# A change to a kernel

A Trainium2 kernel in raw Bass. Each change is traced through the code before it is run; then its result is given, and at the end why.

## The inputs

The reference program's inputs, by name, type and shape:

~~~text
L0_attn_x: float32 [2, 2048, 256]
L0_attn_qkv_w: float32 [768, 256]
L0_attn_qkv_b: float32 [768]
L0_attn_out_w: float32 [256, 256]
L0_attn_out_b: float32 [256]
L0_ffn_router_w0: float32 [256, 32]
L0_ffn_wg0: float32 [32, 256, 128]
L0_ffn_wu0: float32 [32, 256, 128]
L0_ffn_wd0: float32 [32, 128, 256]
L0_ffn_router_w1: float32 [256, 32]
L0_ffn_wg1: float32 [32, 256, 128]
L0_ffn_wu1: float32 [32, 256, 128]
L0_ffn_wd1: float32 [32, 128, 256]
L1_attn_Wq: float32 [256, 256]
L1_attn_Wk: float32 [256, 256]
L1_attn_Wv: float32 [256, 256]
L1_attn_Wb: float32 [256, 16]
L1_attn_Wg: float32 [256, 16]
L1_attn_Wo: float32 [256, 256]
L1_attn_bo: float32 [256]
L1_attn_ln1_g: float32 [256]
L1_attn_ln1_b: float32 [256]
L1_attn_ln2_g: float32 [256]
L1_attn_ln2_b: float32 [256]
L1_attn_w1: float32 [256, 1024]
L1_attn_b1: float32 [1024]
L1_attn_w2: float32 [1024, 256]
L1_attn_b2: float32 [256]
L1_ffn_norm_g: float32 [256]
L1_ffn_norm_b: float32 [256]
L1_ffn_slot_g: float32 [256]
L1_ffn_slot_b: float32 [256]
L1_ffn_scale: float32 [1]
L1_ffn_slot_embeds: float32 [16, 64, 256]
L1_ffn_Wg: float32 [16, 256, 512]
L1_ffn_bg: float32 [16, 512]
L1_ffn_Wu: float32 [16, 256, 512]
L1_ffn_bu: float32 [16, 512]
L1_ffn_Wd: float32 [16, 512, 256]
L1_ffn_bd: float32 [16, 256]
~~~

## The kernel

This version passes the check below. Parts that the changes do not touch are left out, as marked.

~~~python
from contextlib import ExitStack
import numpy as np
import concourse.bass as bass
from concourse import mybir
F32 = mybir.dt.float32
BF16 = mybir.dt.bfloat16
I32 = mybir.dt.int32
U32 = mybir.dt.uint32
ALU = mybir.AluOpType
ACT = mybir.ActivationFunctionType
X = mybir.AxisListType.X
P = 128
D = 256
KD = D // P
B = 2
S = 2048
T = B * S
NT = T // P
# ... lines 19 to 23 left out
    def __init__(self, sem, per=1, ahead=2):
        self.sem, self.per, self.ahead = sem, per, ahead
# ... lines 26 to 29 left out
    def before(self, t, back=None):
        back = self.ahead if back is None else back
        return t * self.per + (self.ahead - back + 1) * self.per
class Transfers:
    def __init__(self, sems, per=1, soft=False):
        self.sems, self.per, self.primed, self.ring = sems, per, 0 if soft else 32, len(sems)
# ... lines 36 to 50 left out
def staged(eng, n, *stages, first=0, unroll=2, alone=None):
    lag = len(stages) - 1 if alone is None else alone
    def peeled(r):
        for s, stage in enumerate(stages):
            if 0 <= r - s < n:
                stage(first + r - s, (r - s) % unroll)
    passes = (n - lag) // unroll
    for r in range(lag):
        peeled(r)
    with eng.Fori(0, passes) as i:
        for r in range(lag, lag + unroll):
            for s, stage in enumerate(stages):
                stage(i * unroll + (first + r - s), (r - s) % unroll)
    for r in range(lag + unroll * passes, n + len(stages) - 1):
        peeled(r)
class Semaphores:
    def __init__(self, nc, lasting):
        self.nc, self.lasting, self.ctx, self.taken = nc, lasting, ExitStack(), []
# ... lines 69 to 72 left out
    def take(self, name, soft=False):
        if soft:
            return self.lasting.enter_context(self.nc.semaphore(name))
        self.taken.append(self.ctx.enter_context(self.nc.semaphore(name)))
        return self.taken[-1]
    def clear(self):
        with self.nc.Block() as block:
            @block.sync
            def _(sp):
                for sem in self.taken:
                    sp.sem_clear(sem)
        self.ctx.close()
        self.taken = []
class Phase:
    def __init__(self, nc, name, sems):
        self.nc, self.name, self.sems, self.ctx = nc, name, sems, ExitStack()
# ... lines 89 to 93 left out
    def sb(self, name, shape, dt=F32):
        return self.ctx.enter_context(self.nc.sbuf_tensor(f"{self.name}_{name}", shape, dt))
    def ps(self, name, shape, dt=F32):
        return self.ctx.enter_context(self.nc.psum_tensor(f"{self.name}_{name}", shape, dt))
    def sem(self, name, soft=False):
        return self.sems.take(f"{self.name}_{name}", soft)
    def steps(self, name, per=1, ahead=2):
        return Steps(self.sem(name), per, ahead)
    def transfers(self, name, per=1, soft=False, ring=2):
        return Transfers([self.sem(f"{name}{p}", soft) for p in range(ring)], per, soft)
    def block(self):
        return self.ctx.enter_context(self.nc.Block())
def row_broadcast(vec, parts=P):
    return vec.rearrange("(a n) -> a n", a=1).to_broadcast([parts, vec.shape[0]])
# ... lines 108 to 117 left out
GT = 4
# ... lines 119 to 146 left out
def phase_qkv(nc, sems, x, qkv_w, qkv_b, rope, qk_sb, v_sb, ident):
# ... lines 148 to 151 left out
    N = NT // GT
    PAIRS = 3
    BN = 2 * GT + 1
    with Phase(nc, "qkv", sems) as ph:
# ... lines 156 to 175 left out
        consts_in = ph.sem("consts_in")
# ... lines 177 to 191 left out
        def _(sp):
            def load(t):
# ... lines 194 to 198 left out
            sp.dma_start(bias[:, :], row_broadcast(qkv_b)).then_inc(consts_in, 16)
            sp.dma_start(rope_sb[:, :, :, :], rope).then_inc(consts_in, 16)
# ... lines 201 to 207 left out
        def _(v):
# ... lines 209 to 254 left out
            v.wait_ge(consts_in, 32)
# ... lines 256 to 358 left out
def phase_attention(nc, sems, qk_sb, v_sb, out_sb, ident, ident_bf, zeros, slots_x, slots_y, zeroed):
# ... lines 360 to 371 left out
    RING = 2
# ... lines 373 to 798 left out
E = 32
# ... lines 800 to 805 left out
def phase_route(nc, sems, x, o_sb, out_w, out_b, routers, x1_sb, xn_sb, lg_sb, top_val, top_idx, ident,
                w_gu, first_experts, w_landed):
    N = NT // GT
    with Phase(nc, "route", sems) as ph:
# ... lines 810 to 830 left out
        consts_in = ph.sem("consts_in")
# ... lines 832 to 850 left out
        def _(sp):
            x_landed.prime(sp)
            sp.dma_start(w_in[:, :, :], out_w.rearrange("(c p) d -> p c d", p=P)).then_inc(consts_in, 16)
            sp.dma_start(bias[:, 0, :], row_broadcast(out_b)).then_inc(consts_in, 16)
            for g, r in enumerate(routers):
                sp.dma_start(r_w[:, :, g * E:(g + 1) * E], r.rearrange("(k p) e -> p k e", p=P)).then_inc(consts_in, 16)
            def load(t, p):
# ... lines 858 to 863 left out
        def _(pool):
# ... lines 865 to 868 left out
            pool.wait_ge(consts_in, 16 * (2 + G))
# ... lines 870 to 877 left out
        def _(pe):
            for s in (w_turned, o_turned, projected, xn_turned, routed):
                s.prime(pe)
            pe.wait_ge(consts_in, 16 * (2 + G))
# ... lines 882 to 940 left out
        def _(v):
# ... lines 942 to 950 left out
            def top(t, p):
# ... lines 952 to 956 left out
                for i in range(GT):
                    for g in range(G):
                        v.max(val8[:, i, g, :], ps_l[p][:, i, g * E:(g + 1) * E]).then_inc(topped.sem, 1)
                v.wait_ge(topped.sem, topped.at(t, 1 + G * GT))
                hold(v, gate)
                for i in range(GT):
                    for g in range(G):
                        v.max_index(idx8[:, i, g, :], val8[:, i, g, :], ps_l[p][:, i, g * E:(g + 1) * E]).then_inc(topped.sem, 1)
# ... lines 965 to 971 left out
def phase_slots(nc, sems, lg_sb, top_val, top_idx, weight, pos, tile_expert, xn_sb, slots_x, scattered):
    TE = SLOT_TILES + 1
    with Phase(nc, "slots", sems) as ph:
# ... lines 975 to 979 left out
        before = ph.sb("before", [P, NT + 1, GE], BF16)
# ... lines 981 to 1100 left out
        def _(pe):
# ... lines 1102 to 1105 left out
            for i, ps in enumerate(ps_w):
# ... lines 1107 to 1112 left out
        def _(pool):
            pool.iota(iota_e[:, :], pattern=[[1, E]], base=0, channel_multiplier=0,
# ... lines 1115 to 1132 left out
def zero_slots(nc, sp, zeros, slots_x, slots_y, zeroed):
    rows = slots_x.shape[0]
    view = slots_x.rearrange("(n p r) c -> n p (r c)", p=P, r=2)
    for n in range(rows // (2 * P)):
# ... lines 1137 to 1139 left out
        sp.dma_start(slots_y[end - P:end, :], zeros[:, 0:D]).then_inc(zeroed, 16)
ZEROINGS = G * (SLOTS + P) // (2 * P) + G
def load_gate_up(sp, w_gu, wg, wu, landed):
    for k in range(KD):
# ... lines 1144 to 1149 stand in the diff
                  slots_x, slots_y, tile_expert, x1_sb, weight, ident):
    N = SLOT_TILES
    base = g * (SLOTS + P)
    with Phase(nc, f"experts{g}", sems) as ph:
# ... lines 1154 to 1164 left out
        if g:
            back = ph.sb("back", [P, BACKS, D])
            back_landed = [ph.sem(f"back_landed{i}", soft=True) for i in range(BACKS)]
            back_scaled = ph.sem("back_scaled")
            back_added = ph.sem("back_added")
        chunk_landed = [ph.sem(f"chunk_landed{c}") for c in range(E // CHUNK if g else 0)]
# ... lines 1171 to 1183 left out
        def _(sp):
# ... lines 1185 to 1189 left out
            def load_chunk(c):
                own = slice(c * CHUNK, (c + 1) * CHUNK)
                for k in range(KD):
                    for i, w in enumerate((wg, wu)):
                        sp.dma_start(w_gu[:, k, own, i, :],
                                     w[own, k * P:(k + 1) * P, :].rearrange("e p h -> p e h")).then_inc(chunk_landed[c], 16)
            sp.wait_ge(scattered[g], 16 * SCATTERS)
            def load(t, p):
                sp.wait_ge(turned.sem, turned.at(t * GT - GT - 1))
# ... lines 1199 to 1206 stand in the diff
                hold(sp, gate)
                sp.dma_start(slots_y[bass.ds(t * GP + base, GP), :].rearrange("(n q) c -> q n c", q=P),
# ... lines 1209 to 1215 stand in the diff
        def _(pool):
            if g == 0:
                scatter_tokens(pool, 0, SCATTERS_EARLY, SCATTERS, xn_sb, pos, slots_x, scattered[0])
                pool.wait_ge(h_t_ready.sem, h_t_ready.at(LOOPS_RUNNING))
# ... lines 1220 to 1246 left out
        def _(pe):
# ... lines 1248 to 1252 left out
            def expert(t):
                return pe.value_load(tile_expert[0:1, g, bass.ds(t, 1)], min_val=0, max_val=E - 1)
# ... lines 1255 to 1259 left out
            def gate_up(t, p):
                e = expert(t)
                if g and isinstance(t, int) and t < E and t % CHUNK == 0:
                    pe.wait_ge(chunk_landed[t // CHUNK], 16 * 2 * KD)
# ... lines 1264 to 1280 left out
        def _(act):
# ... lines 1282 to 1289 left out
            def idle(t, p):
# ... lines 1291 to 1309 left out
def phase_combine(nc, sems, x1_sb, z_sb, weight, pos, slots_y, w_qkv, w_bg, ln_g, ln_b, proj, ident):
    HALVES = ((0, 512), (512, PW))
    N = NT // GT
    NY = TOPK
    with Phase(nc, "comb", sems) as ph:
        w_in = ph.sb("w_in", [P, KD, PW])
        w_s = ph.sb("w_s", [P, KD, PW])
        g_col = ph.sb("g_col", [P, KD])
        b_col = ph.sb("b_col", [P, KD])
# ... lines 1319 to 1340 left out
        consts_in = ph.sem("consts_in")
# ... lines 1342 to 1363 left out
        def _(sp):
            stored.prime(sp)
            for i, w in enumerate(w_qkv):
                sp.dma_start(w_in[:, :, i * D:(i + 1) * D], w.rearrange("(k p) c -> p k c", p=P)).then_inc(consts_in, 16)
            for i, w in enumerate(w_bg):
                sp.dma_start(w_in[:, :, 3 * D + i * H:3 * D + (i + 1) * H], w.rearrange("(k p) c -> p k c", p=P)).then_inc(consts_in, 16)
            with nc.allow_non_contiguous_dma("two short columns"):
                sp.dma_start(g_col[:, :], ln_g.rearrange("(k p) -> p k", p=P)).then_inc(consts_in, 16)
                sp.dma_start(b_col[:, :], ln_b.rearrange("(k p) -> p k", p=P)).then_inc(consts_in, 16)
            def store(t, p):
# ... lines 1374 to 1377 left out
                sp.dma_start(proj[bass.ds(t * GP, GP), :].rearrange("(n q) c -> q n c", q=P), pr[:, p, :, :]).then_inc(stored.sems[p], 32)
# ... lines 1379 to 1405 left out
        def _(v):
            for s in (added, norm_z, norm_h, proj_kept, k_done):
                s.prime(v)
            v.wait_ge(consts_in, 16 * 7)
            for k in range(KD):
                v.tensor_scalar(w_s[:, k, :], w_in[:, k, :], g_col[:, k:k + 1], None, ALU.mult).then_inc(scaled, 1)
                v.tensor_copy(b_wide[:, k, :], b_col[:, k:k + 1].to_broadcast([P, P])).then_inc(scaled, 1)
# ... lines 1413 to 1517 left out
        def _(act):
# ... lines 1519 to 1528 left out
            def keep_h(t, p):
# ... lines 1530 to 1535 left out
                nc.scalar.copy(flat(z_sb[:, t * GT:(t + 1) * GT, :]), flat(z[:, p, :, :])).then_inc(kept.sem, 1)
# ... lines 1537 to 1556 left out
CL = 16
NC = T // CL
NCB = S // CL
# ... lines 1560 to 1562 left out
def phase_gram(nc, sems, proj, gram, factors, decay, gains, halves, ident):
    HC = P // 32
    with Phase(nc, "gram", sems) as ph:
# ... lines 1566 to 1580 left out
        landed = ph.transfers("landed")
# ... lines 1582 to 1595 left out
        def idle(t, p):
            pass
        @block.sync
        def _(sp):
            for s in (landed, stored):
                s.prime(sp)
            for b in range(B):
                sp.dma_start(bg[:, b, :, :], proj[b * S:(b + 1) * S, 3 * D:PW].rearrange("(n t) c -> n t c", t=CL)).then_inc(bg_in, 16)
            def load(t, p):
                sp.wait_ge(turned.sem, turned.before(t))
                hold(sp, gate)
                sp.dma_start(qk_in[:, p, :], proj[bass.ds(t * P, P), 0:2 * D]).then_inc(landed.sems[p], 32)
            def store(t, p):
# ... lines 1609 to 1664 left out
        def _(pe):
            for s in (turned, grams):
                s.prime(pe)
            def turn(t, p):
                pe.wait_ge(landed.sems[p], landed.at(t, p))
# ... lines 1670 to 1691 left out
        def _(act):
            kept.prime(act)
            act.wait_ge(set_up, 3)
            def keep(t, p):
# ... lines 1696 to 1698 left out
                for e in range(2):
                    nc.scalar.activation(rhs[:, p, :, :, e, :].rearrange("q x c i -> q x c i"),
                                         ps_t[p][:, :, :].rearrange("q x (c i) -> q x c i", i=32),
                                         ACT.Copy, scale=halves[:, e:e + 1]).then_inc(kept.sem, 1)
            staged(act, NT, keep)
        @block.vector
        def _(v):
# ... lines 1706 to 1709 left out
            for e in range(2):
                v.tensor_reduce(halves[:, e:e + 1], by_block[:, e:CPT:2], X, ALU.add).then_inc(set_up, 1)
            v.wait_ge(set_up, 3)
            def select(t, p):
                v.wait_ge(stored.sems[p], stored.before(t, p))
                for pair in range(2):
                    got = ps_g[pair][:, :, 0:256].rearrange("q r (x i) -> q r x i", i=32)
                    v.wait_ge(grams.sem, grams.at(t, pair + 1))
                    v.tensor_scalar(tmp[:, pair], got[:, :, :, 0:CL], halves[:, 0:1], None, ALU.mult).then_inc(halved.sem, 1)
# ... lines 1719 to 1725 left out
def phase_lanes(nc, sems, gram, decay, gains, t_p):
    ROUNDS = 2 * B
    with Phase(nc, "lanes", sems) as ph:
# ... lines 1729 to 1732 left out
        landed = ph.transfers("landed")
# ... lines 1734 to 1737 left out
        def rows(x, r):
            return x[r // 2 * S:(r // 2 + 1) * S]
        @block.sync
        def _(sp):
            for s in (landed, stored):
                s.prime(sp)
            def load(r):
                p = r % 2
                sp.wait_ge(sums.sem, sums.before(r))
                sp.dma_start(g_in[:, p].rearrange("q t r a x -> q t (r a x)"),
                             rows(gram, r).rearrange("(n t) c -> n t c", t=CL)[:, :, p * 2 * LW:(p + 1) * 2 * LW]).then_inc(landed.sems[p], 32)
            def store(r):
# ... lines 1750 to 1763 left out
        def _(v):
# ... lines 1765 to 1771 left out
            for r in range(ROUNDS):
                p = r % 2
                v.wait_ge(landed.sems[p], landed.at(r, p))
# ... lines 1775 to 1792 left out
def phase_mix(nc, sems, proj, t_p, factors, halves, w_q, gam_col, u_o, k_end, ident):
    LOADS = 4
    HALF = H // 2
    with Phase(nc, "mix", sems) as ph:
# ... lines 1797 to 1817 left out
        landed = ph.transfers("landed", 3, ring=LOADS)
# ... lines 1819 to 1831 left out
        def idle(t, p):
# ... lines 1833 to 1837 left out
        def _(sp):
            for s in (landed, stored):
                s.prime(sp)
            with nc.allow_non_contiguous_dma("the decay at each chunk's end"):
                sp.dma_start(ends[:, :, :], factors.rearrange("(i n t) a h -> n i t a h", i=B, t=CL)[:, :, CL - 1, 0, :]).then_inc(ends_in, 16)
            def load(t, p):
# ... lines 1844 to 1851 left out
                sp.dma_start(pr[:, p, :], proj[bass.ds(t * P, P), :]).then_inc(landed.sems[p], 32)
                sp.dma_start(tp_in[:, p].rearrange("q x t -> q (x t)"),
                             t_p[bass.ds(t * P, P)].rearrange("n a r x -> n (a r x)")).then_inc(landed.sems[p], 32)
                sp.dma_start(fac_in[:, p].rearrange("q a h -> q (a h)"),
                             factors[bass.ds(t * P, P)].rearrange("n a h -> n (a h)")).then_inc(landed.sems[p], 32)
            def store(t, p):
# ... lines 1858 to 1865 left out
                sp.dma_start(k_end[bass.ds(t * P, P), :], k_out[:, p].rearrange("q h d -> q (h d)")).then_inc(stored.sems[p], 32)
# ... lines 1867 to 1870 left out
        def _(pool):
# ... lines 1872 to 1879 left out
            def scale_kv(t, p):
                beta = pr[:, p, 3 * D:3 * D + H]
                pool.wait_ge(landed.sems[p], landed.at(t, p))
# ... lines 1883 to 1898 left out
        def _(pe):
# ... lines 1900 to 1929 left out
            def turn(t, p):
                pe.wait_ge(y_kept.sem, y_kept.at(t, 1))
                pe.wait_ge(w_q_kept.sem, w_q_kept.before(t))
                for half in range(KD):
                    for i, a in enumerate((0, 2)):
# ... lines 1935 to 1937 left out
            staged(pe, NT, first, second, turn)
        @block.scalar
        def _(act):
            for s in (wide_t, wide_p, x_kept, w_q_kept):
                s.prime(act)
            def widen(p, places, done):
                for e in range(2):
                    nc.scalar.activation(wide[:, p % 2, places, e, :], tp_in[:, p, places, :], ACT.Copy, scale=halves[:, e:e + 1]).then_inc(done.sem, 1)
            def widen_t(t, p):
                act.wait_ge(landed.sems[p], landed.at(t, p))
# ... lines 1948 to 1957 left out
            def keep_w_q(t, p):
                act.wait_ge(turned.sem, turned.at(t))
                hold(act, gate)
                for half in range(KD):
                    nc.scalar.copy(w_q[:, half, bass.ds(t * CPT, CPT), :, :],
                                   ps_t[p % 2][:, half * 2 * P:(half + 1) * 2 * P].rearrange("q (a n t) -> q n a t", a=2, t=CL)).then_inc(w_q_kept.sem, 1)
            staged(act, NT, widen_t, idle, keep_x, idle, keep_w_q, unroll=LOADS)
            act.wait_ge(ends_turned, 1)
            nc.scalar.copy(gam_col[:, :, :].rearrange("q a (i n) -> q i a n", i=B),
# ... lines 1967 to 1969 left out
        def _(v):
# ... lines 1971 to 1976 left out
            def keep_y(t, p):
                got = ps_y[p % 2].rearrange("q (h a d) -> q h a d", a=2, d=HD)
                v.wait_ge(seconds.sem, seconds.at(t))
                v.wait_ge(qk_scaled.sem, qk_scaled.at(t, 1))
                v.wait_ge(turned.sem, turned.before(t))
                v.tensor_tensor(nat[:, p % 2, 2, :, :], got[:, :, 0, :], q_gam[:, p % 2, :, :], ALU.subtract).then_inc(y_kept.sem, 1)
# ... lines 1983 to 1989 stand in the diff
        w = ph.sb("w", [P, 2, SETS, CB, 2 * CL])
        fade = ph.sb("fade", [P, 2, SETS, CB, 32])
        eye = ph.sb("eye", [P, 32])
        own_half = ph.sb("own_half", [P, 2, HD])
# ... lines 1994 to 2011 left out
        def idle(t, p):
            pass
        @block.sync
        def _(sp):
# ... lines 2016 to 2018 left out
            def load(t, p):
# ... lines 2020 to 2022 left out
                for s in range(SETS):
                    b, half = divmod(s, KD)
                    sp.dma_start(k_in[32 * s:32 * s + CL, p, :, :],
                                 k_end.rearrange("(n t) x -> n t x", t=CL)[bass.ds(t * CB + b * NCB, CB)][:, :, half * P:(half + 1) * P].rearrange("n t x -> t n x")).then_inc(k_landed.sems[p], 32)
            def store(t, p):
# ... lines 2028 to 2030 left out
                for s in range(SETS):
                    b, half = divmod(s, KD)
                    sp.dma_start(o_dram.rearrange("(n t) x -> n t x", t=CL)[bass.ds(t * CB + b * NCB, CB)][:, :, half * P:(half + 1) * P].rearrange("n t x -> t n x"),
                                 u[32 * s + CL:32 * s + 2 * CL, p, :, :]).then_inc(stored.sems[p], 32)
            staged(sp, N, load, store)
# ... lines 2036 to 2038 left out
        def _(act):
            u_landed.prime(act)
            def load(t, p):
# ... lines 2042 to 2044 left out
                for s in range(SETS):
                    b, half = divmod(s, KD)
                    rows = u_o.rearrange("(n t) a x -> n t a x", t=CL)[bass.ds(t * CB + b * NCB, CB)]
                    for a in range(2):
                        act.dma_start(u_in[32 * s + CL * a:32 * s + CL * (a + 1), p, :, :],
                                      rows[:, :, a, half * P:(half + 1) * P].rearrange("n t x -> t n x")).then_inc(u_landed.sems[p], 32)
            staged(act, N, load)
        @block.gpsimd
        def _(pool):
# ... lines 2054 to 2057 left out
            def fetch(t, p):
# ... lines 2059 to 2061 left out
                for s in range(SETS):
                    b, half = divmod(s, KD)
                    own = bass.ds(t * CB + b * NCB, CB)
                    pool.tensor_copy(w[:, p, s, :, :], w_q[:, half, own, :, :].rearrange("q n a t -> q n (a t)")).then_inc(fetched.sem, 1)
# ... lines 2066 to 2071 stand in the diff
                s.prime(pe)
            pe.wait_ge(cleared, 7)
            def chunks(t, p):
                pe.wait_ge(fetched.sem, fetched.at(t))
# ... lines 2076 to 2103 left out
            staged(pe, N, chunks)
        @block.vector
        def _(v):
            for s in us + states:
                s.prime(v)
            v.tensor_copy(own_half[:, :, :], halves[:, :].unsqueeze(2).to_broadcast([P, 2, HD])).then_inc(cleared, 1)
# ... lines 2110 to 2113 left out
            def chunks(t, p):
                v.wait_ge(u_landed.sems[p], u_landed.at(t, p))
                v.wait_ge(stored.sems[p], stored.before(t, p))
                for c in range(CB):
# ... lines 2118 to 2122 left out
                    for b in range(B):
                        sets = slice(KD * b, KD * b + KD)
                        v.wait_ge(k_us[b].sem, k_us[b].at(t, c + 1))
                        v.tensor_tensor(state[:, 1 - c % 2, sets, :, :].rearrange("q s e d -> q s (e d)"), ps_u[:, sets, 0:32],
                                        own_half[:, :, :].rearrange("q e d -> q (e d)").unsqueeze(1).to_broadcast([P, KD, 32]),
# ... lines 2128 to 2143 stand in the diff
        y = ph.sb("y", [P, 2, GT, D])
        base = ph.sb("base", [P, 2, GT, D])
        hn = ph.sb("hn", [P, 2, GT, D])
        h_t = ph.sb("h_t", [P, 2, KD, GP])
        hidden = ph.sb("hidden", [P, FB, GP])
# ... lines 2149 to 2153 left out
        rstd = ph.sb("rstd", [P, 2, GT])
        ps_ot = ph.ps("ps_ot", [P, GP])
        ps_ht = ph.ps("ps_ht", [P, GP])
        ps_y = ph.ps("ps_y", [P, GT, D])
# ... lines 2158 to 2165 stand in the diff
        o_landed = ph.transfers("o_landed")
        o_turned = ph.steps("o_turned", KD)
        o_kept = ph.steps("o_kept", KD)
        wo_done = ph.steps("wo_done")
# ... lines 2170 to 2177 left out
        up = ph.steps("up", FB)
        gelu = ph.steps("gelu", FB)
        down = ph.steps("down")
        x3s = ph.steps("x3s")
        x3_kept = ph.steps("x3_kept")
        affine = ph.steps("affine", 2)
        block = ph.block()
# ... lines 2185 to 2209 stand in the diff
            mm.then_inc(shifted, 1)
            pe.wait_ge(scaled, KD)
            def turn_o(t, p):
                pe.wait_ge(o_landed.sems[p], o_landed.at(t, p))
# ... lines 2214 to 2221 left out
            def project(t, p):
                pe.wait_ge(o_kept.sem, o_kept.at(t))
                pe.wait_ge(ys.sem, ys.before(t, 1))
                for i in range(GT):
                    for k in range(KD):
                        mm = pe.matmul(ps_y[:, i, :], o_t[:, p, k, i * P:(i + 1) * P], wo_sb[:, k, :], start=(k == 0), stop=(k == KD - 1))
# ... lines 2228 to 2238 left out
            def mlp(t, p):
                pe.wait_ge(h_kept.sem, h_kept.at(t))
                for f in range(FB):
                    if f > 1:
                        pe.wait_ge(gelu.sem, gelu.at(t, f - 1))
                    else:
                        pe.wait_ge(gelu.sem, gelu.before(t, 1))
                    for k in range(KD):
                        mm = pe.matmul(ps_1[f % 2][:, :], w1_sb[:, k, f, :], h_t[:, p, k, :], start=(k == 0), stop=(k == KD - 1))
# ... lines 2248 to 2253 stand in the diff
                mm.then_inc(down.sem, 1)
            staged(pe, N, turn_o, project, turn_h, mlp)
        @block.scalar
        def _(act):
# ... lines 2258 to 2265 left out
            def idle(t, p):
# ... lines 2267 to 2272 left out
            def activate(t, p):
                act.wait_ge(down.sem, down.before(t, 1))
                for f in range(FB):
                    act.wait_ge(up.sem, up.at(t, f + 1))
                    nc.scalar.activation(hidden[:, f, :], ps_1[f % 2][:, :], ACT.Gelu, bias=b1_col[:, f:f + 1]).then_inc(gelu.sem, 1)
            def keep_x(t, p):
                act.wait_ge(x3s.sem, x3s.at(t))
                hold(act, gate)
                nc.scalar.copy(flat(x_sb[:, bass.ds(t * GT, GT), :]), flat(x3[:, p, :, :])).then_inc(x3_kept.sem, 1)
            staged(act, N, keep_o, idle, keep_h, activate, keep_x)
        @block.vector
        def _(v):
# ... lines 2285 to 2287 left out
            v.tensor_tensor(b1_col[:, :], ps_1[0][:, 0:FB], b1_col[:, :], ALU.add).then_inc(b1_ready, 1)
            for k in range(KD):
                part = w1_sb[:, k, :, :].rearrange("q f c -> q (f c)")
                v.tensor_scalar(part, part, g_col[:, k:k + 1], None, ALU.mult).then_inc(scaled, 1)
            def idle(t, p):
                pass
            def first(t, p):
# ... lines 2295 to 2297 left out
                v.tensor_tensor(flat(y[:, p, :, :]), flat(ps_y[:, :, :]), flat(z_sb[:, bass.ds(t * GT, GT), :]), ALU.add).then_inc(ys.sem, 1)
                v.wait_ge(ys.sem, ys.at(t, 1))
                v.tensor_tensor(y[:, p, :, :], y[:, p, :, :], rows[:, 0:1, :].to_broadcast([P, GT, D]), ALU.add).then_inc(ys.sem, 1)
# ... lines 2301 to 2310 left out
                layer_norm(v, t, norm_x, root_x, x3[:, p], xn[:, p], stats[:, 1], mv[:, 1], veps[:, 1, :], rstd[:, 1, :], gate, twice=True)
            staged(v, N, idle, first, idle, last)
        @block.gpsimd
        def _(pool):
            for s in (bases, root_h, root_x, affine):
# ... lines 2316 to 2322 stand in the diff
            def idle(t, p):
                pass
            def first(t, p):
                root(t, 0, norm_h, root_h)
# ... lines 2327 to 2329 left out
                pool.tensor_tensor(flat(base[:, p, :, :]), flat(y[:, p, :, :]), flat(x_sb[:, bass.ds(t * GT, GT), :]), ALU.add).then_inc(bases.sem, 1)
                pool.wait_ge(bases.sem, bases.at(t, 1))
                pool.tensor_tensor(base[:, p, :, :], base[:, p, :, :], rows[:, 1:2, :].to_broadcast([P, GT, D]), ALU.add).then_inc(bases.sem, 1)
            def last(t, p):
                root(t, 1, norm_x, root_x)
                pool.wait_ge(norm_x.sem, norm_x.at(t))
                pool.tensor_tensor(xn[:, p, :, :], xn[:, p, :, :], rows[:, 2:3, :].to_broadcast([P, GT, D]), ALU.mult).then_inc(affine.sem, 1)
                pool.wait_ge(affine.sem, affine.at(t, 1))
                hold(pool, gate)
                pool.tensor_tensor(z_sb[:, bass.ds(t * GT, GT), :], xn[:, p, :, :], rows[:, 3:4, :].to_broadcast([P, GT, D]), ALU.add).then_inc(affine.sem, 1)
            staged(pool, N, idle, first, idle, last)
# ... lines 2341 to 2346 left out
def phase_soft_turn(nc, sems, xf_sb, xf_t, slot_embeds, slot_g, slot_b, scale, bg, bu, se_t, bias_cols, ident,
                    buffers, weights, landed):
    N = NT // GT
    HALVES = JT // GT
    CONSTS = 16 * 6
    with Phase(nc, "sturn", sems) as ph:
# ... lines 2353 to 2366 left out
        consts_in = ph.sem("consts_in")
# ... lines 2368 to 2380 left out
        def _(sp):
            sp.dma_start(se[:, :, :, :].rearrange("q a n c -> q (a n) c"),
                         slot_embeds.rearrange("e s d -> (e s) d").rearrange("(n p) c -> p n c", p=P)).then_inc(consts_in, 16)
            with nc.allow_non_contiguous_dma("short columns"):
                sp.dma_start(cols[:, 0, :], slot_g.rearrange("(k p) -> p k", p=P)).then_inc(consts_in, 16)
                sp.dma_start(cols[:, 1, :], slot_b.rearrange("(k p) -> p k", p=P)).then_inc(consts_in, 16)
            sp.dma_start(scale_col[:, :], row_broadcast(scale)).then_inc(consts_in, 16)
            for i, vec in enumerate((bg, bu)):
                sp.dma_start(bias_rows[i * SE * FT:(i + 1) * SE * FT, :], vec.rearrange("e (f p) -> (e f) p", p=P)).then_inc(consts_in, 16)
# ... lines 2390 to 2392 left out
        def _(pe):
# ... lines 2394 to 2410 left out
            pe.wait_ge(consts_in, CONSTS)
# ... lines 2412 to 2423 left out
        def _(v):
            v.wait_ge(consts_in, CONSTS)
# ... lines 2426 to 2457 left out
def phase_slot_stats(nc, sems, xf_t, se_t, neg_max, inv_sum, logits_t, ident):
    TB = S // GP
    with Phase(nc, "sstat", sems) as ph:
# ... lines 2461 to 2481 left out
        def idle(t, p, b):
# ... lines 2483 to 2487 left out
        def _(sp):
            stored.prime(sp)
            def store(t, p, b):
# ... lines 2491 to 2569 left out
def phase_dispatch(nc, sems, xf_sb, logit, logits_t, neg_max, inv_sum, slots, token_neg_max, token_inv_sum, ident):
    NB = NS // GP
    with Phase(nc, "disp", sems) as ph:
# ... lines 2573 to 2580 left out
        landed = [ph.sem(f"landed{p}") for p in range(2)]
# ... lines 2582 to 2593 left out
        def idle(t, p, b):
            pass
        @block.sync
        def _(sp):
            for n in range(NT // GT):
                if n >= 2:
                    sp.wait_ge(logits.sem, logits.at((n - 1) * GT - 1))
                sp.dma_start(logit[:, n % 2, :, :], logits_t[n].rearrange("j q c -> q j c")).then_inc(landed[n % 2], 16)
        @block.tensor
        def _(pe):
            for s in (logits, added):
                s.prime(pe)
            def turn(t):
                n, i = divmod(t, GT)
                pe.wait_ge(landed[n % 2], 16 * (n // 2 + 1))
# ... lines 2609 to 2667 left out
RING = 4
def load_soft_expert(sp, t, p, buffers, weights, landed):
    for dst, src in zip(buffers, weights):
        sp.dma_start(dst[:, p], src[bass.ds(t, 1), :, :].rearrange("a (k p) c -> p (a k) c", p=P)).then_inc(landed.sems[p], 32)
def load_logits(sp, t, logit, logits_t, logits_in):
    sp.dma_start(logit[:, t % 2, :, :], logits_t[t].rearrange("j q c -> q j c")).then_inc(logits_in.sems[t % 2], 32)
def phase_soft_experts(nc, sems, slots, bias_cols, buffers, weights, landed, bd, slots_out, logit, logits_t, logits_in):
    wg_sb, wu_sb, wd_sb = buffers
    with Phase(nc, "sexp", sems) as ph:
# ... lines 2677 to 2693 left out
        def _(sp):
            def load(t, p):
# ... lines 2696 to 2713 left out
        def _(pe):
            for s in (up, down):
                s.prime(pe)
            def gate_up(t, p):
                pe.wait_ge(landed.sems[p], landed.at(t, p))
# ... lines 2719 to 2769 left out
def phase_soft_combine(nc, sems, x_sb, logit, logits_t, logits_in, slots_out, token_neg_max, token_inv_sum, out, ident):
    N = NT // GT
    JG = 2
    JP = JT // JG
    with Phase(nc, "scomb", sems) as ph:
# ... lines 2775 to 2792 left out
        def idle(t, p, b):
# ... lines 2794 to 2855 left out
        def _(v):
# ... lines 2857 to 2864 left out
            def finish(t, p, b):
                v.wait_ge(stored.sems[p], stored.before(t, p))
                v.wait_ge(inv_kept.sem, inv_kept.at(t))
                for i in range(GT):
                    v.wait_ge(mixed.sem, mixed.at(t, i + 1))
                    hold(v, gate)
                    v.scalar_tensor_tensor(res[:, p, i, :], ps_o[i % 2][:, 0:D], inv[:, p, i:i + 1],
                                           flat(x_sb[:, bass.ds(t * GT + i, 1), :]), ALU.mult, ALU.add).then_inc(summed.sem, 1)
            per_sequence(v, shift, finish)
def two_layers(nc, t, out):
    scratch = {}
    for name, shape in (("slots_x", [G * (SLOTS + P), D]), ("slots_y", [G * (SLOTS + P), D]), ("proj", [T, PW]),
                        ("gram", [T, 2 * H * CL]), ("t_p", [T, 2, 2, LW]), ("factors", [T, 2, H]),
                        ("u_o", [T, 2, D]), ("k_end", [T, D]), ("delta_out", [T, D]), ("logits_t", [NT // GT, JT, P, GP])):
        scratch[name] = nc.dram_tensor(name, shape, F32, kind="Internal").ap()
    slots_x, slots_y, proj, gram, t_p, factors, u_o, k_end, delta_out, logits_t = scratch.values()
    x = t["L0_attn_x"].rearrange("b s d -> (b s) d")
    soft = {name[7:]: ap for name, ap in t.items() if name.startswith("L1_ffn_")}
    def attn1(*names):
        return [t["L1_attn_" + n] for n in names]
    with ExitStack() as sems, ExitStack() as whole:
        def held(ctx, name, shape, dt=F32):
            return ctx.enter_context(nc.sbuf_tensor(name, shape, dt))
# ... lines 2888 to 2891 left out
        ident = held(whole, "ident", [P, P])
        ident_bf = held(whole, "ident_bf", [P, P], BF16)
        layer = sems.enter_context(Semaphores(nc, sems))
        with Phase(nc, "id", layer) as ph:
            identity(nc, ph, ident)
        z_sb = held(whole, "z_sb", [P, NT, D])
        with ExitStack() as ctx:
            qk_sb = held(ctx, "qk_sb", [P, NT, 2 * D])
            v_sb = held(ctx, "v_sb", [P, NT, D])
            zeros = held(ctx, "zeros", [P, 2 * D])
            phase_qkv(nc, layer, x, t["L0_attn_qkv_w"], t["L0_attn_qkv_b"], t["rope"], qk_sb, v_sb, ident)
# ... lines 2903 to 2908 left out
            phase_attention(nc, layer, qk_sb, v_sb, z_sb, ident, ident_bf, zeros, slots_x, slots_y, zeroed)
        x_sb = held(whole, "x_sb", [P, NT, D])
        weight = held(whole, "weight", [P, NT, G, TOPK])
        pos = held(whole, "pos", [P, NT, G, TOPK], U32)
        tile_expert = held(whole, "tile_expert", [1, G, SLOT_TILES + 1], U32)
        with ExitStack() as ctx:
            w_gu = held(ctx, "w_gu", [P, KD, E, 2, HID])
            experts = [[t[f"L0_ffn_{n}{g}"] for n in ("wg", "wu", "wd")] for g in range(G)]
            with ExitStack() as routed:
                lg_sb = held(routed, "lg_sb", [P, NT, GE])
                top_val = held(routed, "top_val", [P, NT, G, TOPK])
                top_idx = held(routed, "top_idx", [P, NT, G, TOPK])
                phase_route(nc, layer, x, z_sb, t["L0_attn_out_w"], t["L0_attn_out_b"],
                            [t[f"L0_ffn_router_w{g}"] for g in range(G)], x_sb, z_sb, lg_sb, top_val, top_idx, ident,
                            w_gu, experts[0], w_landed)
                phase_slots(nc, layer, lg_sb, top_val, top_idx, weight, pos, tile_expert, z_sb, slots_x, scattered)
            w_d = [held(ctx, "w_d", [P, E, D]), z_sb]
            for g in range(G):
                phase_experts(nc, layer, g, w_gu, w_d[g], w_d[1], experts[g], experts[1][2], w_landed, down_landed, z_sb, pos, scattered,
                              slots_x, slots_y, tile_expert, x_sb, weight, ident)
# ... lines 2929 to 2948 stand in the diff
        token_neg_max = held(whole, "token_neg_max", [P, NT])
        token_inv_sum = held(whole, "token_inv_sum", [P, NT])
        slots = held(whole, "slots", [P, KD, SE, B, SPE])
        with ExitStack() as ctx:
            buffers = [held(ctx, "soft_wg", [P, RING, KD, F]), held(ctx, "soft_wu", [P, RING, KD, F]),
                       held(ctx, "soft_wd", [P, RING, FT, D])]
            weights = [soft["Wg"], soft["Wu"], soft["Wd"]]
            landed = Transfers([layer.take(f"soft_landed{p}") for p in range(RING)], 3, soft=True)
            phase_soft_turn(nc, layer, z_sb, xf_t, soft["slot_embeds"], soft["slot_g"], soft["slot_b"], soft["scale"],
                            soft["bg"], soft["bu"], se_t, bias_cols[:, :, :, :], ident, buffers, weights, landed)
            with ExitStack() as dispatching:
                neg_max = held(dispatching, "neg_max", [P, B * NS])
                inv_sum = held(dispatching, "inv_sum", [P, B * NS])
                phase_slot_stats(nc, layer, xf_t, se_t, neg_max, inv_sum, logits_t, ident)
                logit = xf_t[:, :, :].rearrange("q p (j c) -> q p j c", j=JT)
                phase_dispatch(nc, layer, z_sb, logit, logits_t, neg_max, inv_sum, slots, token_neg_max, token_inv_sum, ident)
            logits_in = Transfers([layer.take(f"logits_in{p}", soft=True) for p in range(2)], soft=True)
            slots_out = z_sb[:, 0:B * JT, :].rearrange("q (b j) d -> q b j d", b=B)
            phase_soft_experts(nc, layer, slots, bias_cols, buffers, weights, landed, soft["bd"], slots_out,
                               logit, logits_t, logits_in)
        phase_soft_combine(nc, layer, x_sb, logit, logits_t, logits_in, slots_out, token_neg_max, token_inv_sum, out, ident)
# ... lines 2970 to 2983 left out
~~~

## The check

Each version is built for the chip and then run in the instruction-level simulator with its race detector on. The run must end, and the outputs must be finite and agree with the reference within bounds. A version can fail by a data race, a semaphore race, a deadlock, NaN or inf, wrong values, a read of memory that it has not written, or a refusal by the build. The simulator fills memory that was never written with NaN and refuses most reads of bytes that still belong to an earlier tile.

## Change 1, to the kernel above

~~~diff
--- before.py
+++ after.py
@@ -1144,6 +1144,7 @@
         for i, w in enumerate((wg, wu)):
             sp.dma_start(w_gu[:, k, :, i, :], w[:, k * P:(k + 1) * P, :].rearrange("e p h -> p e h")).then_inc(landed, 16)
 CHUNK = 4
+CHUNKS_BEHIND = {0: (0,), 1: (1, 2), 2: (3, 4), 3: (5, 6), 4: (7,)}
 BACKS = 6
 LOOPS_RUNNING = 20
 def phase_experts(nc, sems, g, w_gu, w_d, next_w_d, weights, next_down, w_landed, down_landed, xn_sb, pos, scattered,
@@ -1199,8 +1200,8 @@
                 hold(sp, gate)
                 sp.dma_start(xs[:, p * GT:(p + 1) * GT, :],
                              slots_x[bass.ds(t * GP + base, GP), :].rearrange("(n q) c -> q n c", q=P)).then_inc(x_landed.sems[p], 32)
-                if g and isinstance(t, int) and t < 2:
-                    for c in range(1) if t == 0 else range(1, E // CHUNK):
+                if g and isinstance(t, int):
+                    for c in CHUNKS_BEHIND.get(t, ()):
                         load_chunk(c)
             def store(t, p):
                 sp.wait_ge(y_ready.sem, y_ready.at(t * GT + GT - 1))
@@ -1209,7 +1210,7 @@
                              y[:, p * GT:(p + 1) * GT, :]).then_inc(stored.sems[p], 32)
             def idle(t, p):
                 pass
-            staged(sp, N // GT, load, idle, store)
+            staged(sp, N // GT, load, idle, store, alone=2 + len(CHUNKS_BEHIND) // 2 * 2 if g else None)
             for t in (N // GT - 2, N // GT - 1):
                 sp.wait_ge(stored.sems[t % 2], stored.at(t, t % 2))
         @block.gpsimd
@@ -1983,7 +1984,7 @@
                 v.tensor_copy(u_y[:, p, 1, :, :], got[:, :, 1, :]).then_inc(y_kept.sem, 1)
             staged(v, NT, keep_u, keep_y, unroll=LOADS)
 CB = 4
-def phase_chain(nc, sems, w_q, gam_col, halves, u_o, k_end, o_dram, ident):
+def phase_chain(nc, sems, w_q, gam_col, halves, u_o, k_end, o_dram, ident, load_next):
     N = NCB // CB
     SETS = B * KD
     with Phase(nc, "chain", sems) as ph:
@@ -2066,6 +2067,7 @@
                     pool.tensor_tensor(fade[:, p, s, :, :], eye[:, :].unsqueeze(1).to_broadcast([P, CB, 32]),
                                        gam_col[:, half, own].unsqueeze(2).to_broadcast([P, CB, 32]), ALU.mult).then_inc(fetched.sem, 1)
             staged(pool, N, fetch)
+            load_next(pool)
         @block.tensor
         def _(pe):
             for s in w_s + k_us + faded:
@@ -2128,16 +2130,21 @@
                                         ALU.mult).then_inc(states[b].sem, 1)
             staged(v, N, chunks)
 FB = 4 * D // P
-def phase_mlp(nc, sems, o_dram, x_sb, z_sb, wo, bo, ln_g, ln_b, w1, b1, w2, b2, norm_g, norm_b, ident):
+def load_dense(nc, pool, dense, landed, wo, bo, ln_g, ln_b, w1, b1, b2, norm_g, norm_b):
+    wo_sb, w1_sb, g_col, b_col, b1_col, rows = dense
+    pool.dma_start(w1_sb[:, :, :, :].rearrange("q k f c -> q k (f c)"), w1.rearrange("(k p) c -> p k c", p=P)).then_inc(landed, 16)
+    pool.dma_start(wo_sb[:, :, :], wo.rearrange("(k p) c -> p k c", p=P)).then_inc(landed, 16)
+    for i, vec in enumerate((bo, b2, norm_g, norm_b)):
+        pool.dma_start(rows[:, i, :], row_broadcast(vec)).then_inc(landed, 16)
+    with nc.allow_non_contiguous_dma("short columns"):
+        pool.dma_start(g_col[:, :], ln_g.rearrange("(k p) -> p k", p=P)).then_inc(landed, 16)
+        pool.dma_start(b_col[:, :], ln_b.rearrange("(k p) -> p k", p=P)).then_inc(landed, 16)
+        pool.dma_start(b1_col[:, :], b1.rearrange("(f p) -> p f", p=P)).then_inc(landed, 16)
+def phase_mlp(nc, sems, o_dram, x_sb, z_sb, dense, consts_in, w2, ident):
     N = NT // GT
+    wo_sb, w1_sb, g_col, b_col, b1_col, rows = dense
     with Phase(nc, "mlp", sems) as ph:
-        wo_sb = ph.sb("wo_sb", [P, KD, D])
-        w1_sb = ph.sb("w1_sb", [P, KD, FB, P])
         w2_sb = ph.sb("w2_sb", [P, FB, D])
-        g_col = ph.sb("g_col", [P, KD])
-        b_col = ph.sb("b_col", [P, KD])
-        b1_col = ph.sb("b1_col", [P, FB])
-        rows = ph.sb("rows", [P, 4, D])
         neg_half = ph.sb("neg_half", [P, GT])
         o_in = ph.sb("o_in", [P, 2, GT, D])
         o_t = ph.sb("o_t", [P, 2, KD, GP])
@@ -2158,8 +2165,8 @@
         ps_1 = [ph.ps(f"ps_1{i}", [P, GP]) for i in range(2)]
         ps_2 = ph.ps("ps_2", [P, GT, D])
         gate = ph.sem("gate")
-        consts_in = ph.sem("consts_in")
         set_up = ph.sem("set_up")
+        w2_in = ph.sem("w2_in")
         shifted = ph.sem("shifted")
         b1_ready = ph.sem("b1_ready")
         scaled = ph.sem("scaled")
@@ -2185,25 +2192,18 @@
         @block.sync
         def _(sp):
             o_landed.prime(sp)
-            sp.dma_start(w1_sb[:, :, :, :].rearrange("q k f c -> q k (f c)"), w1.rearrange("(k p) c -> p k c", p=P)).then_inc(consts_in, 16)
-            sp.dma_start(wo_sb[:, :, :], wo.rearrange("(k p) c -> p k c", p=P)).then_inc(consts_in, 16)
-            sp.dma_start(w2_sb[:, :, :], w2.rearrange("(f p) c -> p f c", p=P)).then_inc(consts_in, 16)
-            for i, vec in enumerate((bo, b2, norm_g, norm_b)):
-                sp.dma_start(rows[:, i, :], row_broadcast(vec)).then_inc(consts_in, 16)
-            with nc.allow_non_contiguous_dma("short columns"):
-                sp.dma_start(g_col[:, :], ln_g.rearrange("(k p) -> p k", p=P)).then_inc(consts_in, 16)
-                sp.dma_start(b_col[:, :], ln_b.rearrange("(k p) -> p k", p=P)).then_inc(consts_in, 16)
-                sp.dma_start(b1_col[:, :], b1.rearrange("(f p) -> p f", p=P)).then_inc(consts_in, 16)
             def load(t, p):
                 sp.wait_ge(o_turned.sem, o_turned.before(t))
                 hold(sp, gate)
                 sp.dma_start(o_in[:, p, :, :], o_dram[bass.ds(t * GP, GP), :].rearrange("(n q) c -> q n c", q=P)).then_inc(o_landed.sems[p], 32)
-            staged(sp, N, load)
+                if isinstance(t, int) and t == 1:
+                    sp.dma_start(w2_sb[:, :, :], w2.rearrange("(f p) c -> p f c", p=P)).then_inc(w2_in, 16)
+            staged(sp, N, load, alone=2)
         @block.tensor
         def _(pe):
             for s in (o_turned, wo_done, h_turned, up, down):
                 s.prime(pe)
-            pe.wait_ge(consts_in, 16 * 10)
+            pe.wait_ge(consts_in, 16 * 9)
             for f in range(FB):
                 for k in range(KD):
                     mm = pe.matmul(ps_1[0][:, f:f + 1], w1_sb[:, k, f, :], b_col[:, k:k + 1], start=(k == 0), stop=(k == KD - 1))
@@ -2248,6 +2248,7 @@
                     mm.then_inc(up.sem, 1)
                 pe.wait_ge(gelu.sem, gelu.at(t))
                 pe.wait_ge(x3s.sem, x3s.before(t, 1))
+                pe.wait_ge(w2_in, 16)
                 for i in range(GT):
                     for f in range(FB):
                         mm = pe.matmul(ps_2[:, i, :], hidden[:, f, i * P:(i + 1) * P], w2_sb[:, f, :], start=(f == 0), stop=(f == FB - 1))
@@ -2316,7 +2317,7 @@
                 s.prime(pool)
             pool.memset(neg_half[:, :], -0.5).then_inc(set_up, 1)
             pool.wait_ge(set_up, 1)
-            pool.wait_ge(consts_in, 16 * 10)
+            pool.wait_ge(consts_in, 16 * 9)
             def root(t, i, norm, roots):
                 pool.wait_ge(norm.sem, norm.at(t, 2 * GT + 1))
                 pool.tensor_tensor(rstd[:, i, :], veps[:, i, :], neg_half[:, :], ALU.pow).then_inc(roots.sem, 1)
@@ -2929,20 +2930,27 @@
         phase_combine(nc, layer, x_sb, z_sb, weight, pos, slots_y, attn1("Wq", "Wk", "Wv"), attn1("Wb", "Wg"),
                       *attn1("ln1_g", "ln1_b"), proj, ident)
         layer.clear()
-        with ExitStack() as ctx:
-            halves = held(ctx, "halves", [P, 2])
+        with ExitStack() as dense_ctx:
+            halves = held(dense_ctx, "halves", [P, 2])
             with ExitStack() as lanes:
                 decay = held(lanes, "decay", [P, 2 * B, CL, HR, CL])
                 gains = held(lanes, "gains", [P, 2 * B, CL, HR, CL])
                 phase_gram(nc, layer, proj, gram, factors, decay, gains, halves, ident)
                 phase_lanes(nc, layer, gram, decay, gains, t_p)
-            w_q = held(ctx, "w_q", [P, KD, NC, 2, CL])
-            gam_col = held(ctx, "gam_col", [P, KD, NC])
-            phase_mix(nc, layer, proj, t_p, factors, halves, w_q, gam_col, u_o, k_end, ident)
-            layer.clear()
-            phase_chain(nc, layer, w_q, gam_col, halves, u_o, k_end, delta_out, ident)
-        phase_mlp(nc, layer, delta_out, x_sb, z_sb, *attn1("Wo", "bo", "ln2_g", "ln2_b", "w1", "b1", "w2", "b2"),
-                  soft["norm_g"], soft["norm_b"], ident)
+            dense = [held(dense_ctx, "wo_sb", [P, KD, D]), held(dense_ctx, "w1_sb", [P, KD, FB, P]),
+                     held(dense_ctx, "g_col", [P, KD]), held(dense_ctx, "b_col", [P, KD]), held(dense_ctx, "b1_col", [P, FB]),
+                     held(dense_ctx, "rows", [P, 4, D])]
+            def load_next(pool):
+                load_dense(nc, pool, dense, dense_in, *attn1("Wo", "bo", "ln2_g", "ln2_b", "w1", "b1", "b2"),
+                           soft["norm_g"], soft["norm_b"])
+            with ExitStack() as ctx:
+                w_q = held(ctx, "w_q", [P, KD, NC, 2, CL])
+                gam_col = held(ctx, "gam_col", [P, KD, NC])
+                phase_mix(nc, layer, proj, t_p, factors, halves, w_q, gam_col, u_o, k_end, ident)
+                layer.clear()
+                dense_in = layer.take("dense_in")
+                phase_chain(nc, layer, w_q, gam_col, halves, u_o, k_end, delta_out, ident, load_next)
+            phase_mlp(nc, layer, delta_out, x_sb, z_sb, dense, dense_in, *attn1("w2"), ident)
         xf_t = held(whole, "xf_t", [P, KD, T])
         se_t = held(whole, "se_t", [P, KD, NS])
         bias_cols = held(whole, "bias_cols", [P, 2, SE, FT])
~~~

### Trace

1. Hunks in order.
- `CHUNKS_BEHIND` is new.
- In `phase_experts`, SP `load` takes its chunks from that table, and its `staged` gets `alone=2 + len(CHUNKS_BEHIND) // 2 * 2` for g=1. This touches `w_gu`, `chunk_landed` and `x_landed`.
- `phase_chain` gains `load_next`, called on Pool after `staged(pool, N, fetch)`.
- `load_dense` is new: nine Pool DMAs into six held buffers.
- `phase_mlp` loses six `ph.sb` and its own `consts_in`, and gains `w2_in`. SP keeps the `o_in` loads and issues `w2` at t==1 with `alone=2`.
- The PE and Pool waits go from 16*10 to 16*9, and PE waits on `w2_in` before `down`.
- `two_layers` holds `dense` outside `ctx` and takes `dense_in` after `layer.clear()`.

2. Chunk table. The entries are 0; 1,2; 3,4; 5,6; 7. That is eight chunks, and E // CHUNK = 32 // 4 = 8, each once. Each `load_chunk` issues KD*2 = 4 DMAs of 16, so 64, and the PE waits for `16 * 2 * KD` = 64.

3. Are all five keys reached with an integer t? For g=1, `alone` = 2 + 5//2*2 = 6; the conditional binds last, so g=0 gets None and lag 2. `for r in range(lag): peeled(r)` runs r=0..5, so `load` sees integers 0..5, and keys 0..4 are all hit. Loop trip i=0 has r=6: load 6, idle 5, store 4; r=7: load 7, idle 6, store 5. The middle trips add 2i. The slots (r-s)%2 agree with t%2, because unroll is even. The tail starts at 6 + 2*passes and runs to n+1, draining the last two stores. No trip is lost or repeated. Inside the loop t is an expression, so the test is false; tail integers above 4 get the empty tuple.

4. Can SP and PE wait on each other? `load(t)` waits for `turned.at(t * GT - GT - 1)`, which is tile 4t-5. For t=2 that is tile 3, t=3 tile 7, t=4 tile 11. Even if PE turned a tile only after all earlier `gate_up` calls, tile 11 would need chunks 0..2. They were issued by round 1. SP also runs `store(r-2)` in round r, after its load and chunks: store 0 in round 2 needs tile 3 finished, hence chunks 0 and 1, since PE's `gate_up(4)` comes before tile 3 is finished; store 1 in round 3 needs tile 7, hence chunk 2 too; store 2 in round 4 needs tile 11, hence chunk 3 too. Chunk 7 is issued in round 4 after the tile 11 wait, and PE needs it only at tile 28. Later rounds meet no unissued chunk. No cycle closes.

5. Could PE read a chunk without waiting? `if g and isinstance(t, int) and t < E and t % CHUNK == 0` stands unchanged, and PE is in order. How many tiles PE peels is in left-out lines that the diff does not alter. The per-chunk semaphore is waited at its full 64; the Trainium skill's DMA page warns that with several DMAs in flight on one semaphore a lower count can pass early. Chunk timing moves later; the wait moves with it.

6. Pool DMAs in `load_dense`. They count as w1, wo, four rows, g_col, b_col and b1_col: nine, 144 in total, against `16 * 9`. The shapes are those of the removed SP lines: `w1_sb` viewed as q k (f c) is [128, 2, 1024] against w1's p k c; `b1_col` [128, 8] against "(f p) -> p f". The three short columns sit under `allow_non_contiguous_dma`. There is no transpose, so the Pool queue may carry them. The largest descriptor load is b1's 1024 elements, about 64 per engine.

7. Does anything else own the destination bytes while the DMAs fly? `dense` is entered on `dense_ctx` after `lanes` closes, and `w_q`, `gam_col` and the phase buffers of mix and chain are entered later, above it. `ctx` closes before `phase_mlp`, leaving `dense` held. The last user of those bytes, `decay`, ends with the lanes phase, before mix and chain run. So the DMAs overlap no live tensor, and `dense` lasts through mlp. Chain's `pool.tensor_copy` and `fade` work beside them touch other tensors.

8. Semaphore `dense_in`: `layer.take("dense_in")` comes after `layer.clear()`, so it starts clear and is not swept before mlp; no clear is printed between chain and mlp. It is not primed, and the wait is a bare 144, so this is right. Both PE and Pool wait for it before any later clear. The count of semaphores grows by one (`w2_in`). The total cannot be formed from the printed lines.

9. Are all readers in mlp ordered after the nine landings? PE waits itself before `b_col` and `w1_sb`, then increments `shifted`. VectorE's b1 add reads `ps_1[0]`, and its scaling of `w1_sb` reads `g_col`. Its wait is in lines 2285 to 2287, left out. Does one of them still ask 16*10 of `consts_in`? Those lines are outside the diff, and the printed ones do not show. The need to follow `shifted`, because VectorE reads PE's PSUM result, makes a wait on that semaphore the one the data requires, which also covers the DMAs. ScalarE's `bias=b1_col` follows `up`, after PE's `scaled` wait. `rows` is read in VectorE's `first` after `ys`-guarded projection output, and on Pool after its own wait.

10. `w2`: `load` now has lag 2 on N = 32 // 4 = 8, one stage: peeled t=0,1, then (8-2)//2 = 3 trips giving 2..7, and an empty tail `range(8, 8)`. At t=1, `o_turned.before(1)` = 2*per, covered by PE's priming, which precedes its `consts_in` wait, so w2 is issued without any PE result being needed. `hold` itself is left out and its use is unchanged. `pe.wait_ge(w2_in, 16)` precedes the only printed read of `w2_sb` in every trip; the count reaches 16 once and stays there, with one DMA on it.

11. Names and arguments. `load_next` passes Wo, bo, ln2_g, ln2_b, w1, b1, b2, norm_g, norm_b, matching `load_dense`. `phase_mlp(..., dense, dense_in, *attn1("w2"), ident)` matches its header. The unpack order wo, w1, g, b, b1, rows is the same in both functions. `dense_in` is bound before the closure runs.

12. Space: `dense` is 2048 + 8192 + 8 + 8 + 32 + 4096 = 14384 bytes a partition, newly resident in mix and chain; mlp loses as much and gains `halves`, 8 bytes. In mix, `w_q` takes 65536, `gam_col` 2048, and `x_sb` and `z_sb` 32768 each, about 133 KB. The mix buffers are left out, and `pr` at four slots is about 13 KB. The Trainium skill's SBUF page gives about 208 KiB usable. The sum cannot be closed, but nothing printed brings it near.

13. Weighing. No fault follows from printed lines. The riskiest new access is PE and VectorE using `w1_sb` and the other dense buffers filled by DMAs issued in the previous phase; `pe.wait_ge(consts_in, 16 * 9)` on the carried `dense_in` closes it. The remaining doubts are an unseen old-count wait in mlp and the space in mix. The version is expected to pass.

Verdict before the run: it passes the check (chance of passing: 82 in 100).

### Result

The version passed the check.

## Why change 1 passed

A near version read memory that it had not written, or went out of bounds:

~~~text
RuntimeError: Attempt to read data for sbuf tensor mlp_w2_sb (id: 171) accessed memory that's potentially conflicting with
  - w_q (line 2889, 
~~~

From that version to this one:

~~~diff
--- before.py
+++ after.py
@@ -2197,7 +2197,7 @@
                 hold(sp, gate)
                 sp.dma_start(o_in[:, p, :, :], o_dram[bass.ds(t * GP, GP), :].rearrange("(n q) c -> q n c", q=P)).then_inc(o_landed.sems[p], 32)
-                if isinstance(t, int) and t == 0:
+                if isinstance(t, int) and t == 1:
                     sp.dma_start(w2_sb[:, :, :], w2.rearrange("(f p) c -> p f c", p=P)).then_inc(w2_in, 16)
-            staged(sp, N, load)
+            staged(sp, N, load, alone=2)
         @block.tensor
         def _(pe):
@@ -2249,6 +2249,5 @@
                 pe.wait_ge(gelu.sem, gelu.at(t))
                 pe.wait_ge(x3s.sem, x3s.before(t, 1))
-                if isinstance(t, int) and t == 0:
-                    pe.wait_ge(w2_in, 16)
+                pe.wait_ge(w2_in, 16)
                 for i in range(GT):
                     for f in range(FB):
~~~

In the calls traced here, `staged` passes an integer `t` only in peeled rounds; inside `Fori` it passes an expression. In those calls a line under `isinstance(t, int)` is therefore emitted only if its trip is peeled. That rule is in the code of `staged`.

The most fragile access is PE's read of `w2_sb`. SP issues its DMA under `isinstance(t, int) and t == 1`. `staged(sp, N, load, alone=2)` peels t=0 and t=1, so the DMA is emitted once, and the unconditional `pe.wait_ge(w2_in, 16)` stands before every `down` matmul.

In the near version `staged(sp, N, load)` has lag 0. With N = 8, four passes cover everything and the tail is `range(8, 8)`. No `t` is an integer, so the `w2` DMA is never emitted. PE's four stages have lag 3 and two passes: `mlp` sees expressions for 0 to 3 and integers 4 to 7, so its `t == 0` wait is missing too. With both gone nothing hangs, and PE reads `w2_sb`, which nothing has written. The message names that read: `mlp_w2_sb` over bytes of `w_q`, whose context is closed by then.

The same test on `CHUNKS_BEHIND` holds because `alone` is 6 and its keys are 0 to 4.

On a chip. No chip run of this version is shown, and a pass in the simulator leaves that open.

The trace in hindsight. The forecast was right. Step 10 decided it: it counted "peeled t=0,1, then (8-2)//2 = 3 trips giving 2..7" and saw the `w2_in` wait "in every trip". Step 3 made the same count for the chunks. Step 13 ranked the dense buffers as riskiest, though the near fault lay in `w2_sb`, which step 10 had closed. Among the steps resting on left-out lines or a guess: 5 on how many tiles PE peels, 9 on VectorE's wait, 10 on the amount `prime` gives, 7 on which older tiles held the bytes of `dense`, 12 on the space in mix. The pass settles the space and an unmeetable old count in mlp for the build and simulator; the rest of VectorE's wait remains unseen.

To carry over. When a DMA or wait is put under `isinstance(t, int)` in a software-pipelined loop, count which trips that engine's own `staged` call peels; a trip inside `Fori` whose `t` is an expression drops the line silently, on each engine separately.
